# A change to a kernel

A Trainium2 kernel in Tile. Each change is traced through the code before it is run; then its result is given, and at the end why.

## The inputs

From the reference program:

~~~python
kernel_name = 'mk_prb_d2_jaxref_r8_2f1d19'
~~~

The reference program's inputs, by name, type and shape:

~~~text
L0_attn_x: float32 [8, 512, 128]
L0_attn_Wq: float32 [128, 128]
L0_attn_bq: float32 [128]
L0_attn_Wk: float32 [2, 128, 128]
L0_attn_bk: float32 [2, 128]
L0_attn_Wv: float32 [2, 128, 128]
L0_attn_bv: float32 [2, 128]
L0_attn_Wo: float32 [128, 128]
L0_attn_bo: float32 [128]
L0_attn_ln_g: float32 [128]
L0_attn_ln_b: float32 [128]
L0_ffn_router_w: float32 [8, 128]
L0_ffn_router_b: float32 [8]
L0_ffn_expert_w: float32 [8, 128, 128]
L0_ffn_expert_b: float32 [8, 128]
L1_attn_wq: float32 [128, 128]
L1_attn_wk: float32 [128, 128]
L1_attn_wv: float32 [128, 128]
L1_attn_wgq: float32 [128, 64]
L1_attn_wgk: float32 [128, 64]
L1_attn_wgv: float32 [128, 64]
L1_attn_r_out_w: float32 [64, 128]
L1_attn_gate_local_w: float32 [16, 8]
L1_attn_gate_remote_w: float32 [16, 8]
L1_attn_w_out: float32 [128, 128]
L1_ffn_gate_w: float32 [8, 128]
L1_ffn_w1: float32 [8, 128, 512]
L1_ffn_b1: float32 [8, 512]
L1_ffn_w2: float32 [8, 512, 128]
L1_ffn_b2: float32 [8, 128]
~~~

## The kernel

This version passes the check below. Parts that the changes do not touch are left out, as marked.

~~~python
from contextlib import ExitStack
import numpy as np
import concourse.bass as bass
import concourse.tile as tile
from concourse import mybir
from concourse._compat import with_exitstack
F32 = mybir.dt.float32
I32 = mybir.dt.int32
AF = mybir.ActivationFunctionType
ALU = mybir.AluOpType
AX = mybir.AxisListType
PSUM = bass.MemoryType.PSUM
DRAM = bass.MemoryType.DRAM
P = 128
B, N, C = 8, 512, 128
H, D = 16, 8
NT = N // P
E = 8
FF = 512
NFC = FF // P
W = 32
NB = N // W
NLAT = 64
LH, LC = 8, 64
CHUNK = N // NLAT
GB = 4
GT = GB * NT
TILES = (2 * GB * N + E * (P - 1)) // P
NEG = -1.0e30
SCALE = 1.0 / float(np.sqrt(np.float32(D)))
EPS = 1e-5
def _columns(widths):
    at, out = 0, {}
    for name, w in widths:
        out[name] = (at, at + w)
        at += w
    return out, at
_WCOL, _WN = _columns(
# ... lines 39 to 44 left out
_CCOL, _CN = _columns(
# ... lines 46 to 51 left out
def _constants():
    c = np.zeros((P, _CN), np.float32)
    p = np.arange(P)
    def put(name, a):
        lo, hi = _CCOL[name]
        c[: a.shape[0], lo:hi] = a.reshape(a.shape[0], hi - lo)
    put("ident", np.eye(P))
    put("heads", p[:, None] // D == p[None, :] // D)
    put("head16", p[:, None] // D == np.arange(H)[None, :])
    put("head4", (p[:, None] // D) % 4 == np.arange(4)[None, :])
    put("head8", np.arange(LC)[:, None] // D == np.arange(LH)[None, :])
    pair = 2 * np.arange(4)[None, :, None] + (p // NLAT)[:, None, None]
    put("gv", np.arange(LC)[None, None, :] // D == pair)
    i, j = (p % W)[:, None, None], np.arange(2 * W)[None, None, :]
    seen = (j > i) & (j <= i + W) & ((np.arange(NB // 2)[None, :, None] > 0) | (j >= W))
    put("lmask", np.where(seen, 0.0, NEG))
    pos = (np.arange(NT)[None, :] * P + p[:, None])[:, :, None]
    put("rmask", np.where(np.arange(NLAT)[None, None, :] <= pos // CHUNK, 0.0, NEG))
    put("first", np.broadcast_to(E - np.arange(E), (P, NT, E)))
    put("before", p[:, None] < p[None, :])
    put("iota", np.broadcast_to(p, (P, P)))
    put("part4", p[:, None] // NFC)
    put("chunk4", p[:, None] % NFC == np.arange(NFC)[None, :])
    put("token", np.arange(GT)[None, :] * P + p[:, None])
    return c
@with_exitstack
def two_layers_kernel(
    ctx: ExitStack,
    tc: tile.TileContext,
    x: bass.AP,
    wpack: bass.AP,
    cpack: bass.AP,
    bkv: bass.AP,
    router_b: bass.AP,
    expert_w: bass.AP,
    experts_b: bass.AP,
    r_out_w: bass.AP,
    w1: bass.AP,
    w2: bass.AP,
    out: bass.AP,
):
    nc = tc.nc
    const = ctx.enter_context(tc.tile_pool(name="const", bufs=1))
    io = ctx.enter_context(tc.tile_pool(name="io", bufs=2))
    keep = ctx.enter_context(tc.tile_pool(name="keep", bufs=2))
    work = ctx.enter_context(tc.tile_pool(name="work", bufs=2))
    small = ctx.enter_context(tc.tile_pool(name="small", bufs=2))
    dram = ctx.enter_context(tc.tile_pool(name="dram", bufs=4, space=DRAM))
    ps = ctx.enter_context(tc.tile_pool(name="ps", bufs=6, space=PSUM))
    ps_pv = ctx.enter_context(tc.tile_pool(name="ps_pv", bufs=1, space=PSUM))
    def load_x(b):
        t = io.tile([P, NT, C], F32, tag="x", name=f"x_{b}")
        nc.sync.dma_start(t, x[b].rearrange("(t p) c -> p t c", p=P))
        return t
    x_first = load_x(0)
    wsb = const.tile([P, _WN], F32, name="wsb")
    nc.sync.dma_start(wsb, wpack)
    csb = const.tile([P, _CN], F32, name="csb")
    nc.scalar.dma_start(csb, cpack)
    bkv_bc = const.tile([P, 4 * C], F32, name="bkv_bc")
    nc.sync.dma_start(bkv_bc, bkv.partition_broadcast(P))
    rb_bc = const.tile([P, E], F32, name="rb_bc")
    nc.sync.dma_start(rb_bc, router_b.partition_broadcast(P))
    we_sb = const.tile([P, E, C], F32, name="we_sb")
    nc.scalar.dma_start(we_sb, expert_w)
    eb_sb = const.tile([E, 2, C], F32, name="eb_sb")
    nc.sync.dma_start(eb_sb, experts_b)
    ro_sb = const.tile([LC, C], F32, name="ro_sb")
    nc.sync.dma_start(ro_sb, r_out_w)
    def wt(name):
        lo, hi = _WCOL[name]
        return wsb[:, lo:hi]
    def ct(name):
        lo, hi = _CCOL[name]
        return csb[:, lo:hi]
# ... lines 127 to 131 left out
    m_half = const.tile([P, NT], F32, name="m_half")
    nc.gpsimd.memset(m_half, -0.5)
    one = const.tile([P, 1], F32, name="one")
    nc.gpsimd.memset(one, 1.0)
    zero_b = const.tile([P, 1], F32, name="zero_b")
    nc.gpsimd.memset(zero_b, 0.0)
    zero = zero_b[:]
    ones = const.tile([P, P], F32, name="ones")
    nc.gpsimd.memset(ones, 1.0)
    wq0 = const.tile([P, C], F32, name="wq0")
    nc.vector.tensor_add(wq0, wt("q0"), ident)
    wkv0 = const.tile([P, 4, C], F32, name="wkv0")
# ... lines 144 to 149 left out
    bq_half = const.tile([P, 1], F32, name="bq_half")
    nc.vector.tensor_scalar_mul(bq_half, wt("bq"), 0.5)
    smask = const.tile([P, P], F32, name="smask")
    nc.vector.tensor_scalar_mul(smask, ct("heads"), 1.0 / (N * N))
    wgl = const.tile([P, 2, P], F32, name="wgl")
    nc.vector.tensor_scalar_mul(wgl[:, 0], ct("heads"), wt("gl"))
    nc.vector.tensor_scalar_mul(wgl[:, 1], ct("heads"), wt("gr"))
    wo1 = const.tile([P, C], F32, name="wo1")
    nc.vector.tensor_scalar_mul(wo1, wt("o1"), 0.5)
    hm8 = const.tile([LC, LH], F32, name="hm8")
    nc.vector.tensor_scalar_mul(hm8, ct("head8")[:LC], 1.0 / CHUNK)
    gvm = const.tile([P, 4, LC], F32, name="gvm")
# ... lines 162 to 164 left out
    b1r = const.tile([E * NFC, P], F32, name="b1r")
    def mm(o, lhsT, rhs, start=True, stop=True):
        nc.tensor.matmul(o, lhsT, rhs, start=start, stop=stop)
    def bank(name, parts=P):
        return ps.tile([parts, 512], F32, tag="bank", name=name)
# ... lines 170 to 172 left out
    def layernorm(dst, src, name):
        st = small.tile([P, NT, 6], F32, tag="st", name=f"st{name}")
        mv = small.tile([P, NT, 2], F32, tag="mv", name=f"mv{name}")
        for t in range(NT):
            nc.vector.bn_stats(st[:, t, :], src[:, t, :])
        for t in range(NT):
            nc.vector.bn_aggr(mv[:, t, :], st[:, t, :])
        ve = small.tile([P, NT], F32, tag="ve", name=f"ve{name}")
        nc.vector.tensor_scalar_add(ve, mv[:, :, 1], EPS)
        rstd = small.tile([P, NT], F32, tag="rstd", name=f"rstd{name}")
        nc.gpsimd.tensor_tensor(rstd, ve, m_half, ALU.pow)
        for t in range(NT):
            nc.vector.tensor_scalar(
                dst[:, t, :], src[:, t, :], mv[:, t, 0:1], rstd[:, t : t + 1],
                ALU.subtract, ALU.mult,
            )
    def transposed(src, name):
        tp = bank(f"tp{name}")
        for t in range(NT):
            nc.tensor.transpose(tp[:, t * P : (t + 1) * P], src[:, t, :], ident)
        return tp
    def inverse_norm(ss, shape, name):
        y = small.tile(shape, F32, tag="nr", name=f"nr{name}", bufs=1)
        t = small.tile(shape, F32, tag="nt", name=f"nt{name}", bufs=1)
# ... lines 197 to 199 left out
        for _ in range(3):
# ... lines 201 to 205 left out
        rn = small.tile(shape, F32, tag="rn", name=f"rn{name}")
        nc.vector.reciprocal(rn, t)
        return rn
    def gates(xT, wr, bias, name, picks=(None,), g=None):
        lp = bank(f"lp{name}")
        for t in range(NT):
            mm(lp[:, t * E : (t + 1) * E], xT[:, t * P : (t + 1) * P], wr)
        lpv = lp[:, : NT * E].rearrange("p (t e) -> p t e", e=E)
        sh = [P, NT, E]
        lg = small.tile(sh, F32, tag="lg", name=f"lg{name}")
        if bias is None:
            nc.vector.tensor_copy(lg, lpv)
        else:
            nc.vector.tensor_tensor(lg, lpv, bias.unsqueeze(1).to_broadcast(sh), ALU.add)
        def spread(a):
            return a.unsqueeze(2).to_broadcast(sh)
        def top_of(v, k, one_hot=None):
            mx = small.tile([P, NT], F32, tag=f"mx{k}", name=f"mx{k}{name}")
            nc.vector.tensor_reduce(mx, v, AX.X, ALU.max)
            eq = small.tile(sh, F32, tag=f"eq{k}", name=f"eq{k}{name}")
            nc.vector.tensor_tensor(eq, v, spread(mx), ALU.is_equal)
            nc.vector.tensor_tensor(eq, eq, first_pri, ALU.mult)
            pm = small.tile([P, NT], F32, tag=f"pm{k}", name=f"pm{k}{name}")
            nc.vector.tensor_reduce(pm, eq, AX.X, ALU.max)
            if one_hot is None:
                one_hot = small.tile(sh, F32, tag=f"oh{k}", name=f"oh{k}{name}")
            nc.vector.tensor_tensor(one_hot, eq, spread(pm), ALU.is_equal)
            return mx, one_hot
        mx, chosen = top_of(lg, 0, picks[0])
        ex = small.tile(sh, F32, tag="ex", name=f"ex{name}")
        nc.vector.tensor_tensor(ex, lg, spread(mx), ALU.subtract)
        nc.scalar.activation(ex, ex, AF.Exp, bias=zero)
        se = small.tile([P, NT], F32, tag="se", name=f"se{name}")
        nc.vector.tensor_reduce(se, ex, AX.X, ALU.add)
        rs = small.tile([P, NT], F32, tag="rse", name=f"rse{name}")
        nc.vector.reciprocal(rs, se)
        if len(picks) == 2:
            l2 = small.tile(sh, F32, tag="l2", name=f"l2{name}")
            nc.vector.scalar_tensor_tensor(l2, chosen, NEG, lg, ALU.mult, ALU.add)
            _, second = top_of(l2, 1, picks[1])
            both = small.tile(sh, F32, tag="both", name=f"both{name}")
            nc.vector.tensor_add(both, chosen, second)
            chosen = both
        if g is None:
            g = small.tile(sh, F32, tag="g", name=f"g{name}")
        nc.vector.tensor_mul(g, ex, chosen)
        nc.vector.tensor_tensor(g, g, spread(rs), ALU.mult)
        return g
    def gate_rows(g, name):
        gp = bank(f"gp{name}")
        for t in range(NT):
            nc.tensor.transpose(gp[:E, t * P : (t + 1) * P], g[:, t, :], ident)
        gT = keep.tile([E, N], F32, tag="gT", name=f"gT{name}")
        nc.scalar.copy(gT, gp[:E])
        return gT
    def spread_gate(gd, e, name):
        g = keep.tile([P, N], F32, tag="gbc", name=f"gbc{name}_{e}", bufs=4)
        nc.sync.dma_start(g, gd[e].partition_broadcast(P))
        return g
    def softmax(sps, mask, n, name):
        k = 512 // n
        sh = [P, k, n]
        sm = work.tile(sh, F32, tag="sm", name=f"sm{name}")
        nc.vector.tensor_tensor(sm, sps.rearrange("p (k n) -> p k n", n=n), mask, ALU.add)
        mx = small.tile([P, k], F32, tag="amx", name=f"amx{name}")
        nc.vector.tensor_reduce(mx, sm, AX.X, ALU.max)
        pe = work.tile(sh, F32, tag="pe", name=f"pe{name}", bufs=3)
        nc.gpsimd.tensor_tensor(
            pe, sm, mx.unsqueeze(2).to_broadcast(sh), ALU.subtract
        )
        nc.scalar.activation(pe, pe, AF.Exp, bias=zero, scale=SCALE)
        sd = small.tile([P, k], F32, tag="asd", name=f"asd{name}")
        nc.vector.tensor_reduce(sd, pe, AX.X, ALU.add)
        rd = small.tile([P, k], F32, tag="ard", name=f"ard{name}")
        nc.vector.reciprocal(rd, sd)
        pr = work.tile(sh, F32, tag="pr", name=f"pr{name}")
        nc.gpsimd.tensor_tensor(pr, pe, rd.unsqueeze(2).to_broadcast(sh), ALU.mult)
        return pr.rearrange("p k n -> p (k n)").rearrange("p (t q) -> p t q", q=P)
    middle, late = {}, {}
    x_rows = [dram.tile([GB * N, C], F32, tag="xr", name=f"x_rows_{h}", bufs=2) for h in range(B // GB)]
    y_rows = [dram.tile([TILES * P, C], F32, tag="yr", name=f"y_rows_{h}", bufs=2) for h in range(B // GB)]
    picked = [
        keep.tile([P, 2, GT, E], F32, tag="picked", name=f"picked_{h}") for h in range(B // GB)
    ]
    weight = [keep.tile([P, GT, E], F32, tag="weight", name=f"weight_{h}") for h in range(B // GB)]
    places = {}
    def layer0(b):
        nm = f"_{b}"
        x_sb = xs.pop(b)
        xn = work.tile([P, NT, C], F32, tag="tok", name="xn" + nm, bufs=6)
        layernorm(xn, x_sb, "a" + nm)
        yield
        tp = transposed(xn, "a" + nm)
        xT = keep.tile([P, N], F32, tag="xT", name="xT" + nm, bufs=1)
        nc.scalar.copy(xT, tp)
        yield
        kv = work.tile([P, NT, 4 * C], F32, tag="kv", name="kv" + nm, bufs=1)
        for t in range(NT):
            kp = bank(f"kp{nm}_{t}")
            mm(kp, xT[:, t * P : (t + 1) * P], wkv0.rearrange("p k c -> p (k c)"))
            nc.vector.tensor_tensor(kv[:, t, :], kp, bkv_bc, ALU.add)
        kk = kv[:, :, : 2 * C]
        k2 = work.tile([P, NT, 2 * C], F32, tag="k2", name="k2" + nm, bufs=1)
        nc.scalar.activation(k2, kk, AF.Tanh, bias=zero, scale=0.5)
        nc.vector.scalar_tensor_tensor(k2, k2, 1.0, kk, ALU.add, ALU.mult)
        ks = work.tile([P, NT, 2 * C], F32, tag="ks", name="ks" + nm, bufs=1)
        nc.scalar.activation(ks, k2, AF.Square, bias=one[:])
# ... lines 313 to 315 left out
        q2 = work.tile([P, N], F32, tag="tok", name="q2" + nm, bufs=6)
        nc.scalar.activation(q2, qp, AF.Tanh, bias=bq_half[:], scale=0.5)
        qx = work.tile([P, N], F32, tag="tok", name="qx" + nm, bufs=6)
        nc.vector.tensor_scalar_add(qx, qp, wt("bq"))
        nc.vector.scalar_tensor_tensor(q2, q2, 1.0, qx, ALU.add, ALU.mult)
        nc.vector.tensor_scalar_add(q2, q2, 1.0)
        qs = work.tile([P, N], F32, tag="tok", name="qs" + nm, bufs=6)
        nc.scalar.activation(qs, q2, AF.Square, bias=zero)
        yield
        g = gates(xT, wt("r0"), rb_bc[:], "0" + nm)
        yield
        k8 = "p t (h d) -> p (t h) d"
        ss = small.tile([P, NT * 2 * H], F32, tag="ss", name="ss" + nm, bufs=1)
        nc.vector.tensor_reduce(ss, ks.rearrange(k8, d=D), AX.X, ALU.add)
        rk = inverse_norm(ss, [P, NT * 2 * H], "k" + nm)
        nc.vector.scalar_tensor_tensor(
            ks.rearrange(k8, d=D), k2.rearrange(k8, d=D), 1.0,
            rk.unsqueeze(2).to_broadcast([P, NT * 2 * H, D]), ALU.add, ALU.mult,
        )
        gT = gate_rows(g, "0" + nm)
        gd = dram.tile([E, N], F32, tag="gd", name="gd" + nm)
        nc.sync.dma_start(gd, gT)
        yield
        np_ = bank("np" + nm)
        for t in range(NT):
            mm(np_[:, t * H : (t + 1) * H], qs[:, t * P : (t + 1) * P], ct("head16"))
        nq = small.tile([P, NT * H], F32, tag="nq", name="nq" + nm)
# ... lines 343 to 353 left out
        s0 = work.tile([P, C], F32, tag="s0", name="s0" + nm, bufs=1)
        nc.vector.tensor_mul(s0, sp[:, :C], smask)
        s01 = work.tile([P, C], F32, tag="s01", name="s01" + nm, bufs=1)
# ... lines 357 to 359 left out
        for t in range(NT):
            ts = slice(t * P, (t + 1) * P)
            mm(op[:, ts], q2[:, ts], s01)
        o = work.tile([P, NT, C], F32, tag="tok", name="o" + nm, bufs=6)
        nc.vector.tensor_tensor(
# ... lines 365 to 368 left out
        on = work.tile([P, NT, C], F32, tag="tok", name="on" + nm, bufs=6)
        layernorm(on, o, "b" + nm)
        yield
        rp = bank("rp" + nm)
        mm(rp, eb_sb[:, 0, :], gT, stop=False)
        for e in range(E):
            xg = work.tile([P, N], F32, tag="xg", name=f"xg{nm}_{e}")
            eng = nc.gpsimd if e % 2 else nc.vector
            eng.tensor_tensor(xg, xT, spread_gate(gd, e, "0" + nm), ALU.mult)
            mm(rp, we_sb[:, e, :], xg, start=False, stop=False)
            if e == 1:
                tp = transposed(on, "b" + nm)
                oT = work.tile([P, N], F32, tag="tok", name="oT" + nm, bufs=6)
                nc.vector.tensor_scalar(oT, tp, wt("ln_g"), wt("ln_b"), ALU.mult, ALU.add)
            yield
        mm(rp, wt("o0"), oT, start=False)
        rT = work.tile([P, NT, P], F32, tag="tok", name="rT" + nm, bufs=6)
        nc.scalar.activation(
            rT.rearrange("p t n -> p (t n)"), rp, AF.Identity, bias=wt("bo")
        )
        yield
        tp = transposed(rT, "c" + nm)
        x1 = keep.tile([P, NT, C], F32, tag="x1", name="x1" + nm, bufs=B)
        nc.vector.tensor_add(
# ... lines 393 to 395 left out
        xn2 = work.tile([P, NT, C], F32, tag="tok", name="xn2" + nm, bufs=6)
        layernorm(xn2, x1, "d" + nm)
        h, hb = divmod(b, GB)
        nc.sync.dma_start(
            x_rows[h][hb * N : (hb + 1) * N].rearrange("(t p) c -> p t c", p=P), xn2
        )
        yield
        tp = transposed(xn2, "d" + nm)
        x2p = keep.tile([P, W + N], F32, tag="x2p", name="x2p" + nm, bufs=4)
        nc.vector.memset(x2p[:, :W], 0.0)
        nc.scalar.copy(x2p[:, W:], tp)
        x2 = x2p[:, W:]
        yield
        ts = slice(hb * NT, (hb + 1) * NT)
        gates(
            x2, wt("r1"), None, "1" + nm, (picked[h][:, 0, ts], picked[h][:, 1, ts]),
            weight[h][:, ts],
        )
        middle[b] = (x1, x2p)
        yield
    def attention1(b):
        nm = f"_{b}"
# ... lines 418 to 422 left out
        qT = work.tile([P, N], F32, tag="qT", name="qT" + nm, bufs=1)
        nc.scalar.copy(qT, pj)
        qe = work.tile([P, NB, 4, W], F32, tag="qe", name="qe" + nm, bufs=1)
# ... lines 426 to 431 left out
        kT = work.tile([P, W + N], F32, tag="kT", name="kT" + nm, bufs=1)
# ... lines 433 to 437 left out
        pool = work.tile([P, 2, NLAT], F32, tag="pool", name="pool" + nm)
# ... lines 439 to 444 left out
        lq = work.tile([LC, N], F32, tag="lq", name="lq" + nm, bufs=1)
        nc.scalar.copy(lq, pj)
        lke = work.tile([LC, LH, NLAT], F32, tag="lke", name="lke" + nm, bufs=1)
# ... lines 448 to 453 left out
        vw = work.tile([P, 2, 4, C], F32, tag="vw", name="vw" + nm, bufs=1)
        for hf in range(2):
            pj = bank(f"vj{nm}_{hf}")
            for pr in range(4):
                for par in range(2):
# ... lines 459 to 462 left out
                    )
            nc.scalar.copy(vw[:, hf], pj.rearrange("p (a c) -> p a c", c=C))
        yield
        pj = bank("lv" + nm)
        mm(pj[:, :LC], pool[64:].rearrange("p a n -> p (a n)"), ident[64:, 64:])
        lve = work.tile([P, 4, LC], F32, tag="lve", name="lve" + nm, bufs=1)
# ... lines 469 to 471 left out
        gsb = work.tile([P, 2, N], F32, tag="gsb", name="gsb" + nm, bufs=1)
# ... lines 473 to 477 left out
        rem_p = ps_pv.tile([LC, N], F32, tag="pv", name="rem_p" + nm)
        aT = keep.tile([P, N], F32, tag="aT", name="aT" + nm, bufs=2)
        loc = work.tile([P, N], F32, tag="tok", name="loc" + nm, bufs=6)
        pvs = {}
        def scores(u):
            sps = bank(f"sc{nm}_{u}")
            if u < NT:
                mm(sps, lq[:, u * P : (u + 1) * P], lke.rearrange("p h n -> p (h n)"))
                return softmax(
                    sps, rmask[:, u : u + 1, :].to_broadcast([P, LH, NLAT]), NLAT, f"{nm}_{u}"
                )
            hf, r = divmod(u - NT, 4)
            rows = slice(32 * r, 32 * r + 32)
            for j in range(8):
                blk = 8 * hf + j
                mm(
                    sps[:, j * 64 : (j + 1) * 64],
                    qe[rows, blk].rearrange("p h q -> p (h q)"),
                    kT[rows, blk * W : (blk + 2) * W],
                )
            mask = lmask[:, 1:2, :].to_broadcast([P, 8, 2 * W]) if hf else lmask
            return softmax(sps, mask, 2 * W, f"{nm}_{u}")
        def turned(u, pr):
            tp = transposed(pr, f"u{nm}_{u}")
            pT = work.tile([P, 4, P], F32, tag="pT", name=f"pT{nm}_{u}", bufs=3)
            cp = nc.vector.tensor_copy if u % 2 else nc.scalar.copy
            cp(pT.rearrange("p a q -> p (a q)"), tp)
            return pT
        def values(u, pT):
            if u < NT:
                for hp in range(4):
                    mm(
                        rem_p[:, u * P : (u + 1) * P], lve[:, hp, :], pT[:, hp, :],
                        start=hp == 0, stop=hp == 3,
                    )
                if u == NT - 1:
                    rem = work.tile([LC, N], F32, tag="rem", name="rem" + nm, bufs=1)
                    nc.scalar.copy(rem, rem_p)
                    pj = bank("ro" + nm)
                    mm(pj, ro_sb, rem)
                    nc.vector.scalar_tensor_tensor(
                        aT, gsb[:, 1, :], 1.0, pj, ALU.add, ALU.mult
                    )
                return
            hf, r = divmod(u - NT, 4)
            rows = slice(32 * r, 32 * r + 32)
            if r == 0:
                pvs[hf] = ps_pv.tile([P, 2, 4, 4, W], F32, tag="pv", name=f"pv{nm}_{hf}")
            pv = pvs[hf]
            for a in range(4):
                for par in range(2):
                    half = slice(64 * par, 64 * par + 64)
                    mm(
                        pv[rows, par, a].rearrange("p h q -> p (h q)"),
                        vw[half, hf, a, rows], pT[half, a, :],
                    )
            if r < 3:
                return
            lv = loc[:, hf * 256 : (hf + 1) * 256].rearrange(
                "p (a r q) -> p a r q", r=2, q=W
            )
            for par in range(2):
                own = lv[:, :, par, :]
                nc.vector.tensor_scalar_mul(own, pv[:, par, :, 0, :], head4[:, 0:1])
                for hl in range(1, 4):
                    nc.vector.scalar_tensor_tensor(
                        own, pv[:, par, :, hl, :], head4[:, hl : hl + 1], own,
                        ALU.mult, ALU.add,
                    )
# ... lines 547 to 569 left out
    def route(h):
        nm = f"_{h}"
        pick, n2 = picked[h], 2 * GT
        m = small.tile([P, GT, E], F32, tag="m", name="m" + nm, bufs=1)
# ... lines 574 to 581 left out
        run = small.tile([P, 2, half + GT, E], F32, tag="run", name="run" + nm, bufs=1)
        nc.vector.memset(run[:, :, :half], 0.0)
        nc.vector.tensor_copy(run[:, 0, half:], tot[:, : GT * E].rearrange("p (t e) -> p t e", e=E))
        at, step = 0, 1
# ... lines 586 to 591 left out
        ni = small.tile([P, E], I32, tag="ni", name="ni" + nm, bufs=1)
        nc.vector.tensor_scalar_add(ni, run[:, at, half + GT - 1], float(P - 1))
        nc.vector.tensor_single_scalar(ni, ni, 7, ALU.arith_shift_right)
        upto = small.tile([P, 2, 4 + E], F32, tag="upto", name="upto" + nm, bufs=1)
# ... lines 596 to 603 left out
        base = small.tile([P, E], F32, tag="base", name="base" + nm, bufs=1)
        nc.vector.tensor_scalar_mul(base, upto[:, ut, 3 : 3 + E], float(P))
        yield
        past = small.tile([P, TILES, E], F32, tag="past", name="past" + nm, bufs=1)
# ... lines 608 to 612 left out
        own = small.tile([P, TILES], F32, tag="own", name="own" + nm, bufs=1)
        nc.vector.tensor_reduce(own, past, AX.X, ALU.add)
        nc.vector.tensor_scalar_min(own, own, float(E - 1))
        own_i = small.tile([1, TILES], I32, tag="own_i", name="own_i" + nm)
        nc.vector.tensor_copy(own_i, own[:1])
        ek = E * NFC
        oh = small.tile([ek, TILES], F32, tag="oh", name="oh" + nm, bufs=1)
        nc.vector.tensor_scalar(oh, own[:ek], ct("part4")[:ek], None, ALU.is_equal)
        ohk = small.tile([ek, NFC, TILES], F32, tag="ohk", name="ohk" + nm, bufs=1)
# ... lines 622 to 627 left out
        bias = small.tile([P, NFC, TILES], F32, tag="bias", name="bias" + nm)
        nc.scalar.copy(bias, bp[:, : NFC * TILES].rearrange("p (k j) -> p k j", j=TILES))
        yield
        pos = small.tile([P, GT, E], F32, tag="pos", name="pos" + nm, bufs=1)
# ... lines 632 to 639 left out
        both = small.tile(sh, F32, tag="pw", name="pw" + nm, bufs=1)
        nc.vector.tensor_tensor(both, pick, pos.unsqueeze(1).to_broadcast(sh), ALU.mult)
        place = small.tile([P, n2], F32, tag="place", name="place" + nm, bufs=1)
        nc.vector.tensor_reduce(place, both.rearrange("p a t e -> p (a t) e"), AX.X, ALU.add)
        place_i = small.tile([P, n2], I32, tag="place_i", name="place_i" + nm)
        nc.vector.tensor_copy(place_i, place)
        gw = small.tile([P, n2], F32, tag="gw", name="gw" + nm, bufs=1)
        both = small.tile(sh, F32, tag="pw", name="gpw" + nm, bufs=1)
        nc.vector.tensor_tensor(both, pick, weight[h].unsqueeze(1).to_broadcast(sh), ALU.mult)
        nc.vector.tensor_reduce(gw, both.rearrange("p a t e -> p (a t) e"), AX.X, ALU.add)
        ji = small.tile([P, n2], I32, tag="ji", name="ji" + nm, bufs=1)
        nc.vector.tensor_single_scalar(ji, place_i, 7, ALU.arith_shift_right)
        jf = small.tile([P, n2], F32, tag="jf", name="jf" + nm, bufs=1)
        nc.vector.tensor_copy(jf, ji)
        rf = small.tile([P, n2], F32, tag="rf", name="rf" + nm, bufs=1)
        nc.vector.scalar_tensor_tensor(rf, jf, -float(P), place, ALU.mult, ALU.add)
        yield
        inv = bank("inv" + nm)
        for q in range(n2 // NT):
            ts = slice(q * NT, (q + 1) * NT)
            ohr = work.tile([P, NT, P], F32, tag="tok", name=f"ohr{nm}_{q}", bufs=6)
            nc.vector.tensor_tensor(
                ohr, ct("iota").unsqueeze(1).to_broadcast([P, NT, P]),
                rf[:, ts].unsqueeze(2).to_broadcast([P, NT, P]), ALU.is_equal,
            )
            shj = [P, NT, TILES]
            ohj = small.tile(shj, F32, tag="ohj", name=f"ohj{nm}_{q}", bufs=1)
# ... lines 667 to 670 left out
            tw = small.tile([P, 2, NT, TILES], F32, tag="tw", name=f"tw{nm}_{q}", bufs=1)
            t0 = (q * NT) % GT
            nc.gpsimd.tensor_tensor(
                tw[:, 0], ohj, ct("token")[:, t0 : t0 + NT].unsqueeze(2).to_broadcast(shj), ALU.mult
            )
            nc.gpsimd.tensor_tensor(
                tw[:, 1], ohj, gw[:, ts].unsqueeze(2).to_broadcast(shj), ALU.mult
            )
            for t in range(NT):
                mm(
                    inv[:, : 2 * TILES].rearrange("p (a j) -> p a j", j=TILES),
                    ohr[:, t], tw[:, :, t],
                    start=q == 0 and t == 0, stop=q == n2 // NT - 1 and t == NT - 1,
                )
            yield
        token_i = small.tile([P, TILES], I32, tag="token_i", name="token_i" + nm)
        nc.vector.tensor_copy(token_i, inv[:, :TILES])
        scale = small.tile([P, TILES], F32, tag="scale", name="scale" + nm)
        nc.vector.tensor_copy(scale, inv[:, TILES : 2 * TILES])
        places[h] = (place_i, token_i, scale, bias, own_i)
        yield
    QUAD, AHEAD = 4, 2
    def experts1(h):
        nm = f"_{h}"
        place_i, token_i, scale, bias, own_i = places[h]
        ws, xgs, xts, hts = {}, {}, {}, {}
        def fetch(j):
            if j % QUAD == 0:
                n = min(QUAD, TILES - j)
                _, regs = nc.values_load_multi_w_load_instructions(
                    own_i[0:1, j : j + n], engines=(mybir.EngineType.SP,), min_val=0, max_val=E - 1,
                    skip_runtime_bounds_check_because="a count of experts, held under E on the chip",
                )
                fetch.regs = regs
            w = work.tile([P, 2 * FF], F32, tag="w12", name=f"w12{nm}_{j}", bufs=AHEAD + 1)
            e = bass.ds(fetch.regs[j % QUAD], 1)
            nc.sync.dma_start(w[:, :FF], w1[e].rearrange("e p f -> (e p) f"))
            nc.sync.dma_start(
                w[:, FF:].rearrange("p (k c) -> p k c", c=C),
                w2[e].rearrange("e (k p) c -> p (e k) c", p=P),
            )
            ws[j] = w
        def gather(q):
            js = range(q * QUAD, min((q + 1) * QUAD, TILES))
            if not len(js):
                return
            xg = work.tile([P, QUAD, C], F32, tag="xgt", name=f"xgt{nm}_{q}", bufs=2)
            for a, j in enumerate(js):
                nc.gpsimd.indirect_dma_start(
                    xg[:, a], None, x_rows[h],
                    bass.IndirectOffsetOnAxis(ap=token_i[:, j : j + 1], axis=0),
                )
            xgs[q] = xg
        def turn(q):
            if q not in xgs:
                return
            xg = xgs.pop(q)
            n = min(QUAD, TILES - q * QUAD)
            tp = bank(f"tpx{nm}_{q}")
            for a in range(n):
                nc.tensor.transpose(tp[:, a * P : (a + 1) * P], xg[:, a], ident)
            xt = work.tile([P, QUAD * P], F32, tag="xt", name=f"xt{nm}_{q}", bufs=2)
            nc.scalar.copy(xt[:, : n * P], tp[:, : n * P])
            xts[q] = xt
# ... lines 735 to 741 left out
        for j in range(TILES + 1):
            if j < TILES:
# ... lines 744 to 755 left out
                ht = work.tile([P, NFC, P], F32, tag="ht", name=f"ht{nm}_{j}", bufs=2)
# ... lines 757 to 762 left out
            if j:
# ... lines 764 to 771 left out
                if a == 0:
                    ys = work.tile([P, QUAD, C], F32, tag="ys", name=f"ys{nm}_{q}", bufs=2)
# ... lines 774 to 781 left out
    def output(b):
        nm = f"_{b}"
# ... lines 784 to 786 left out
        yg = work.tile([P, 2, NT, C], F32, tag="yg", name="yg" + nm, bufs=1)
        for a in range(2):
            for t in range(NT):
                col = a * GT + hb * NT + t
                nc.gpsimd.indirect_dma_start(
                    yg[:, a, t], None, y_rows[h],
                    bass.IndirectOffsetOnAxis(ap=place_i[:, col : col + 1], axis=0),
                )
        yield
        nc.gpsimd.tensor_tensor(yg[:, 0], yg[:, 0], yg[:, 1], ALU.add)
        nc.gpsimd.tensor_tensor(x1, x1, yg[:, 0], ALU.add)
        nc.sync.dma_start(out[b].rearrange("(t p) c -> p t c", p=P), x1)
        yield
    def load_next(b):
        xs[b] = load_x(b)
        yield
    xs = {0: x_first}
    plan = []
    def put(stage, arg, steps, begin, end):
        plan.append((stage, arg, steps, begin, end))
    L0, A1 = 56.0, 78.0
    for b in range(B):
        if b:
            put(load_next, b, 1, (b - 1) * L0, (b - 1) * L0 + 1)
        put(layer0, b, 21, b * L0, (b + 1) * L0 + 12)
        put(attention1, b, 21, L0 + 14 + b * A1, L0 + 14 + (b + 1) * A1 + 6)
    F0, F1 = GB * L0 + 14, B * L0 + 14
    put(route, 0, 14, F0, F0 + 20)
    put(experts1, 0, 2 * TILES + 2, F0 + 20, F1)
    put(route, 1, 14, F1, F1 + 20)
    put(experts1, 1, 2 * TILES + 2, F1 + 20, L0 + 14 + B * A1 - 10)
    for b in range(B):
        done = max(L0 + 14 + (b + 1) * A1 + 6, F1 if b < GB else L0 + 14 + B * A1 - 10) + 2
        put(output, b, 3, done, done + 20)
    events = sorted(
        (begin + (k + 0.5) / steps * (end - begin), n, k)
        for n, (_, _, steps, begin, end) in enumerate(plan)
        for k in range(steps)
    )
    running = {n: stage(arg) for n, (stage, arg, _, _, _) in enumerate(plan)}
    for _, n, k in events:
        last = k == plan[n][2] - 1
        if n in running and next(running[n], "done") == "done":
            del running[n]
        elif last:
            for _ in running.pop(n):
                pass
_OUTS = [((B, N, C), "float32")]
def _laid_out(i):
    np_ = {k: np.asarray(v) for k, v in i.items()}
    parts = {
        "q0": np_["L0_attn_Wq"].T,
        "kv0": np.concatenate([w.T for n in ("Wk", "Wv") for w in np_["L0_attn_" + n]], 1),
        "o0": np_["L0_attn_Wo"].T,
        "r0": np_["L0_ffn_router_w"].T,
        "q1": np_["L1_attn_wq"],
        "k1": np_["L1_attn_wk"],
        "v1": np_["L1_attn_wv"],
        "gq": np_["L1_attn_wgq"],
        "gkv": np.concatenate([np_["L1_attn_wgk"], np_["L1_attn_wgv"]], 1),
        "o1": np_["L1_attn_w_out"],
        "r1": np_["L1_ffn_gate_w"].T,
        "bq": np_["L0_attn_bq"].reshape(P, 1),
        "bo": np_["L0_attn_bo"].reshape(P, 1),
        "ln_g": np_["L0_attn_ln_g"].reshape(P, 1),
        "ln_b": np_["L0_attn_ln_b"].reshape(P, 1),
        "gl": np_["L1_attn_gate_local_w"].reshape(P, 1),
        "gr": np_["L1_attn_gate_remote_w"].reshape(P, 1),
        "b1": np_["L1_ffn_b1"].reshape(E * NFC, P).T,
    }
    return {
        "x": np_["L0_attn_x"],
        "wpack": np.concatenate([parts[n] for n in _WCOL], 1),
        "cpack": _constants(),
        "bkv": np.concatenate([np_["L0_attn_bk"].reshape(-1), np_["L0_attn_bv"].reshape(-1)]),
        "router_b": np_["L0_ffn_router_b"],
        "expert_w": np_["L0_ffn_expert_w"].transpose(2, 0, 1),
        "experts_b": np.stack([np_["L0_ffn_expert_b"], np_["L1_ffn_b2"]], 1),
        "r_out_w": np_["L1_attn_r_out_w"],
        "w1": np_["L1_ffn_w1"],
        "w2": np_["L1_ffn_w2"],
    }
def kernel(**inputs):
# ... lines 870 to 873 left out
    arrays, args = {}, []
    for name, a in _laid_out(inputs).items():
        a = np.ascontiguousarray(a)
        arrays[f"in_{name}_dram"] = a
        args.append(nc.dram_tensor(f"in_{name}_dram", a.shape, mybir.dt.from_np(a.dtype), kind="ExternalInput").ap())
    for i, (shape, dtype) in enumerate(_OUTS):
        dt = mybir.dt.from_np(np.dtype(dtype))
        args.append(nc.dram_tensor(f"out_{i}_dram", shape, dt, kind="ExternalOutput").ap())
# ... lines 882 to 886 left out
~~~

## The check

Each version is built for the chip and then run in the instruction-level simulator with its race detector on. The run must end, and the outputs must be finite and agree with the reference within bounds. A version can fail by a data race, a semaphore race, a deadlock, NaN or inf, wrong values, a read of memory that it has not written, or a refusal by the build. The simulator fills memory that was never written with NaN and refuses most reads of bytes that still belong to an earlier tile. Tile gives a tile its slot at its first write; tiles of one tag take their slots in the order in which the code first writes them, while other ready work may be reordered; a deadlock over slots is found when the kernel is built.

## Change 1, to the kernel above

~~~diff
--- before.py
+++ after.py
@@ -74,6 +74,205 @@
     put("chunk4", p[:, None] % NFC == np.arange(NFC)[None, :])
     put("token", np.arange(GT)[None, :] * P + p[:, None])
     return c
+class Op:
+    __slots__ = (
+        "engine", "emit", "uses", "time", "delay", "rank", "after", "before", "start", "end",
+        "missing", "opens", "claims", "index", "follows",
+    )
+class Recorder:
+    AHEAD = 60.0
+    ENGINES = {"tensor": "PE", "vector": "DVE", "scalar": "ACT", "gpsimd": "POOL", "sync": "SP"}
+    def __init__(self, nc):
+        self.nc = nc
+        self.ops, self.seen, self.tiles = [], {}, {}
+        self.stage = (0.0, 0.0)
+        self.marks = []
+        for name in self.ENGINES:
+            setattr(self, name, _Engine(self, name))
+    def begin(self, start, end):
+        self.marks.append((len(self.ops), start, end))
+    def add(self, engine, emit, writes, reads, time, delay):
+        op = Op()
+        op.engine, op.emit, op.time, op.delay = engine, emit, time, delay
+        op.index, op.follows = len(self.ops), None
+        op.uses = [(a, True) for a in writes] + [(a, False) for a in reads]
+        self.ops.append(op)
+    @staticmethod
+    def _box(ap):
+        t = ap.tensor
+        pairs = [tuple(p) for p in ap.ap]
+        if getattr(ap, "space", None) == DRAM or str(ap.space).endswith(bass.MemoryType.DRAM):
+            lo = ap.offset
+            return t, 0, 1, lo, lo + sum((n - 1) * s for s, n in pairs) + 1
+        pitch = int(np.prod(list(t.shape)[1:]))
+        p0, lo = divmod(ap.offset, pitch)
+        return t, p0, p0 + pairs[0][1], lo, lo + sum((n - 1) * abs(s) for s, n in pairs[1:]) + 1
+    def _links(self):
+        bounds = [m[0] for m in self.marks] + [len(self.ops)]
+        for (at, start, end), stop in zip(self.marks, bounds[1:]):
+            total = sum(op.time for op in self.ops[at:stop]) or 1.0
+            done = 0.0
+            for op in self.ops[at:stop]:
+                op.rank = start + (end - start) * done / total
+                done += op.time
+        log = {}
+        for op in self.ops:
+            op.after, op.before, op.opens = {}, [], []
+            if op.follows:
+                op.after[op.follows.index] = op.follows
+            for ap, write in op.uses:
+                t, p0, p1, lo, hi = self._box(ap)
+                past = log.setdefault(t.name, [])
+                if not past and getattr(t, "tag", None) is not None:
+                    op.opens.append(t)
+                kept = []
+                for entry in past:
+                    other, w, q0, q1, l, h = entry
+                    if (write or w) and other is not op and p0 < q1 and q0 < p1 and lo < h and l < hi:
+                        op.after[other.index] = other
+                        if write and p0 <= q0 and q1 <= p1 and lo <= l and h <= hi:
+                            continue
+                    kept.append(entry)
+                kept.append((op, write, p0, p1, lo, hi))
+                log[t.name] = kept
+                if getattr(t, "tag", None) is not None:
+                    users = self.tiles.setdefault(t.name, [t, []])[1]
+                    if not users or users[-1] is not op:
+                        users.append(op)
+        for op in self.ops:
+            for other in op.after.values():
+                other.before.append(op)
+    def order(self):
+        self._links()
+        slots, holders = {}, {}
+        for t, users in self.tiles.values():
+            slots.setdefault(t.tag, [0.0] * (t.tag_meta.bufs or 1))
+        left = {name: len(users) for name, (t, users) in self.tiles.items()}
+        uses = {}
+        for name, (t, users) in self.tiles.items():
+            for op in users:
+                uses.setdefault(op.index, []).append(t)
+        promised = {}
+        for op in self.ops:
+            op.claims = list(op.opens)
+            for t in op.opens:
+                if t._space == PSUM:
+                    for user in self.tiles[t.name][1]:
+                        op.claims += [c for c in user.opens if c not in op.claims]
+        queues = {}
+        for op in sorted(self.ops, key=lambda op: (op.rank, op.index)):
+            for t in op.opens:
+                if t._space != PSUM:
+                    queues.setdefault(t.tag, []).append(t.name)
+        at_head = {tag: 0 for tag in queues}
+        by_rank = sorted(self.ops, key=lambda op: (op.rank, op.index))
+        oldest = 0
+        free = dict.fromkeys(("PE", "DVE", "ACT", "POOL", "SP"), 0.0)
+        ready = {e: [] for e in free}
+        for op in self.ops:
+            op.missing = len(op.after)
+            op.start, op.end = 0.0, None
+            if not op.missing:
+                ready[op.engine].append(op)
+        out = []
+        while len(out) < len(self.ops):
+            best = None
+            while by_rank[oldest].end is not None:
+                oldest += 1
+            limit = by_rank[oldest].rank + self.AHEAD
+            for e, ops in ready.items():
+                pick = None
+                for op in ops:
+                    if op.rank > limit:
+                        continue
+                    at = op.start
+                    for t in op.claims:
+                        if t.name in promised:
+                            if t in op.opens:
+                                at = max(at, promised[t.name])
+                        elif slots[t.tag] and (
+                            t.tag not in queues or queues[t.tag][at_head[t.tag]] == t.name
+                        ):
+                            at = max(at, min(slots[t.tag]))
+                        else:
+                            at = None
+                            break
+                    if at is None:
+                        continue
+                    key = (max(at, free[e]), op.rank, op.index)
+                    if pick is None or key < pick[0]:
+                        pick = (key, op)
+                if pick is not None and (best is None or pick[0] < best[0]):
+                    best = pick
+            if best is None:
+                raise RuntimeError("no instruction can begin: too few buffers")
+            (at, _, _), op = best
+            e = op.engine
+            ready[e].remove(op)
+            for t in op.claims:
+                if t.name not in promised:
+                    promised[t.name] = min(slots[t.tag])
+                    slots[t.tag].remove(promised[t.name])
+                    if t.tag in queues:
+                        at_head[t.tag] += 1
+            op.start, op.end = at, at + op.time
+            free[e] = op.end
+            for t in uses.get(op.index, ()):
+                left[t.name] -= 1
+                holders[t.name] = max(holders.get(t.name, 0.0), op.end + op.delay)
+                if not left[t.name]:
+                    slots[t.tag].append(holders[t.name])
+            for other in op.before:
+                lag = 0.0 if other.engine == e and op.delay < 1.0 else op.delay
+                other.start = max(other.start, op.end + lag)
+                other.missing -= 1
+                if not other.missing:
+                    ready[other.engine].append(other)
+            out.append(op)
+        return out
+    def emit(self, tc):
+        order = self.order()
+        self.span = max(op.end for op in order)
+        with tc.manual_schedule():
+            for op in order:
+                op.emit()
+class _Engine:
+    def __init__(self, recorder, name):
+        self._r, self._name = recorder, name
+    def __getattr__(self, method):
+        r, name = self._r, self._name
+        call = getattr(getattr(r.nc, name), method)
+        def record(*args, **kwargs):
+            aps = [a for a in (*args, *kwargs.values()) if isinstance(a, bass.AP)]
+            aps += [
+                a.ap for a in (*args, *kwargs.values()) if isinstance(a, bass.IndirectOffsetOnAxis)
+            ]
+            time, delay = _duration(name, method, aps)
+            r.add(r.ENGINES[name], lambda: call(*args, **kwargs), aps[:1], aps[1:], time, delay)
+        return record
+def _duration(engine, method, aps):
+    def free(ap):
+        return int(np.prod(list(ap.shape)[1:]))
+    out = free(aps[0])
+    if "dma" in method:
+        size = 4e-6 * int(np.prod(list(aps[0].shape)))
+        return (1.0, 2.4) if engine == "gpsimd" else (0.07, 2.2 + 5.0 * size)
+    if engine == "tensor":
+        if method == "transpose":
+            return 0.11, 0.2
+        return 2 * max(0.00084 * free(aps[2]), 0.05 + 0.00047 * free(aps[1])), 0.2
+    n = max([out] + [free(a) for a in aps[1:2]])
+    if engine == "scalar":
+        return (0.18 if method == "copy" else 0.27) + 0.00083 * n, 0.08
+    if engine == "gpsimd":
+        if n < 8:
+            return 1.05, 0.08
+        return 0.05 + 0.0022 * n, 0.08
+    if method == "reciprocal":
+        return 0.15 + 0.0062 * n, 0.06
+    sbuf = all(bass.MemoryType.PSUM not in str(a.space) for a in aps)
+    fast = sbuf and method in ("tensor_scalar", "tensor_scalar_mul", "tensor_scalar_add", "tensor_copy", "memset")
+    return 0.155 + (0.00055 if fast else 0.00104) * n, 0.06
 @with_exitstack
 def two_layers_kernel(
     ctx: ExitStack,
@@ -90,7 +289,8 @@
     w2: bass.AP,
     out: bass.AP,
 ):
-    nc = tc.nc
+    nc = Recorder(tc.nc)
+    nc.begin(0.0, 0.0)
     const = ctx.enter_context(tc.tile_pool(name="const", bufs=1))
     io = ctx.enter_context(tc.tile_pool(name="io", bufs=2))
     keep = ctx.enter_context(tc.tile_pool(name="keep", bufs=2))
@@ -259,7 +459,7 @@
         nc.scalar.copy(gT, gp[:E])
         return gT
     def spread_gate(gd, e, name):
-        g = keep.tile([P, N], F32, tag="gbc", name=f"gbc{name}_{e}", bufs=4)
+        g = keep.tile([P, N], F32, tag="gbc", name=f"gbc{name}_{e}", bufs=3)
         nc.sync.dma_start(g, gd[e].partition_broadcast(P))
         return g
     def softmax(sps, mask, n, name):
@@ -292,7 +492,7 @@
     def layer0(b):
         nm = f"_{b}"
         x_sb = xs.pop(b)
-        xn = work.tile([P, NT, C], F32, tag="tok", name="xn" + nm, bufs=6)
+        xn = work.tile([P, NT, C], F32, tag="xn", name="xn" + nm, bufs=1)
         layernorm(xn, x_sb, "a" + nm)
         yield
         tp = transposed(xn, "a" + nm)
@@ -313,13 +513,13 @@
         yield
         qp = bank("qp" + nm)
         mm(qp, wq0, xT)
-        q2 = work.tile([P, N], F32, tag="tok", name="q2" + nm, bufs=6)
+        q2 = work.tile([P, N], F32, tag="q2", name="q2" + nm, bufs=1)
         nc.scalar.activation(q2, qp, AF.Tanh, bias=bq_half[:], scale=0.5)
-        qx = work.tile([P, N], F32, tag="tok", name="qx" + nm, bufs=6)
+        qx = work.tile([P, N], F32, tag="qx", name="qx" + nm, bufs=1)
         nc.vector.tensor_scalar_add(qx, qp, wt("bq"))
         nc.vector.scalar_tensor_tensor(q2, q2, 1.0, qx, ALU.add, ALU.mult)
         nc.vector.tensor_scalar_add(q2, q2, 1.0)
-        qs = work.tile([P, N], F32, tag="tok", name="qs" + nm, bufs=6)
+        qs = work.tile([P, N], F32, tag="qs", name="qs" + nm, bufs=1)
         nc.scalar.activation(qs, q2, AF.Square, bias=zero)
         yield
         g = gates(xT, wt("r0"), rb_bc[:], "0" + nm)
@@ -360,29 +560,29 @@
         for t in range(NT):
             ts = slice(t * P, (t + 1) * P)
             mm(op[:, ts], q2[:, ts], s01)
-        o = work.tile([P, NT, C], F32, tag="tok", name="o" + nm, bufs=6)
+        o = work.tile([P, NT, C], F32, tag="xn", name="o" + nm, bufs=1)
         nc.vector.tensor_tensor(
             o.rearrange("p t (h d) -> p (t h) d", d=D),
             op.rearrange("p (h d) -> p h d", d=D),
             rq.unsqueeze(2).to_broadcast([P, NT * H, D]), ALU.mult,
         )
-        on = work.tile([P, NT, C], F32, tag="tok", name="on" + nm, bufs=6)
+        on = work.tile([P, NT, C], F32, tag="qx", name="on" + nm, bufs=1)
         layernorm(on, o, "b" + nm)
         yield
         rp = bank("rp" + nm)
         mm(rp, eb_sb[:, 0, :], gT, stop=False)
         for e in range(E):
-            xg = work.tile([P, N], F32, tag="xg", name=f"xg{nm}_{e}")
+            xg = work.tile([P, N], F32, tag=f"xg{e % 2}", name=f"xg{nm}_{e}", bufs=1)
             eng = nc.gpsimd if e % 2 else nc.vector
             eng.tensor_tensor(xg, xT, spread_gate(gd, e, "0" + nm), ALU.mult)
             mm(rp, we_sb[:, e, :], xg, start=False, stop=False)
             if e == 1:
                 tp = transposed(on, "b" + nm)
-                oT = work.tile([P, N], F32, tag="tok", name="oT" + nm, bufs=6)
+                oT = work.tile([P, N], F32, tag="oT", name="oT" + nm, bufs=1)
                 nc.vector.tensor_scalar(oT, tp, wt("ln_g"), wt("ln_b"), ALU.mult, ALU.add)
             yield
         mm(rp, wt("o0"), oT, start=False)
-        rT = work.tile([P, NT, P], F32, tag="tok", name="rT" + nm, bufs=6)
+        rT = work.tile([P, NT, P], F32, tag="qs", name="rT" + nm, bufs=1)
         nc.scalar.activation(
             rT.rearrange("p t n -> p (t n)"), rp, AF.Identity, bias=wt("bo")
         )
@@ -393,7 +593,7 @@
             x1.rearrange("p t c -> p (t c)"), x_sb.rearrange("p t c -> p (t c)"), tp
         )
         yield
-        xn2 = work.tile([P, NT, C], F32, tag="tok", name="xn2" + nm, bufs=6)
+        xn2 = work.tile([P, NT, C], F32, tag="oT", name="xn2" + nm, bufs=1)
         layernorm(xn2, x1, "d" + nm)
         h, hb = divmod(b, GB)
         nc.sync.dma_start(
@@ -477,7 +677,7 @@
         yield
         rem_p = ps_pv.tile([LC, N], F32, tag="pv", name="rem_p" + nm)
         aT = keep.tile([P, N], F32, tag="aT", name="aT" + nm, bufs=2)
-        loc = work.tile([P, N], F32, tag="tok", name="loc" + nm, bufs=6)
+        loc = work.tile([P, N], F32, tag="loc", name="loc" + nm, bufs=1)
         pvs = {}
         def scores(u):
             sps = bank(f"sc{nm}_{u}")
@@ -499,7 +699,7 @@
             return softmax(sps, mask, 2 * W, f"{nm}_{u}")
         def turned(u, pr):
             tp = transposed(pr, f"u{nm}_{u}")
-            pT = work.tile([P, 4, P], F32, tag="pT", name=f"pT{nm}_{u}", bufs=3)
+            pT = work.tile([P, 4, P], F32, tag=f"pT{u % 2}", name=f"pT{nm}_{u}", bufs=2)
             cp = nc.vector.tensor_copy if u % 2 else nc.scalar.copy
             cp(pT.rearrange("p a q -> p (a q)"), tp)
             return pT
@@ -657,7 +857,7 @@
         inv = bank("inv" + nm)
         for q in range(n2 // NT):
             ts = slice(q * NT, (q + 1) * NT)
-            ohr = work.tile([P, NT, P], F32, tag="tok", name=f"ohr{nm}_{q}", bufs=6)
+            ohr = work.tile([P, NT, P], F32, tag="ohr", name=f"ohr{nm}_{q}", bufs=1)
             nc.vector.tensor_tensor(
                 ohr, ct("iota").unsqueeze(1).to_broadcast([P, NT, P]),
                 rf[:, ts].unsqueeze(2).to_broadcast([P, NT, P]), ALU.is_equal,
@@ -693,22 +893,29 @@
     def experts1(h):
         nm = f"_{h}"
         place_i, token_i, scale, bias, own_i = places[h]
-        ws, xgs, xts, hts = {}, {}, {}, {}
+        ws, xgs, xts, hts, numbers = {}, {}, {}, {}, {}
         def fetch(j):
             if j % QUAD == 0:
                 n = min(QUAD, TILES - j)
-                _, regs = nc.values_load_multi_w_load_instructions(
-                    own_i[0:1, j : j + n], engines=(mybir.EngineType.SP,), min_val=0, max_val=E - 1,
-                    skip_runtime_bounds_check_because="a count of experts, held under E on the chip",
-                )
-                fetch.regs = regs
+                number = own_i[0:1, j : j + n]
+                def load(q=j // QUAD):
+                    _, numbers[q] = tc.nc.values_load_multi_w_load_instructions(
+                        number, engines=(mybir.EngineType.SP,), min_val=0, max_val=E - 1,
+                        skip_runtime_bounds_check_because="a count of experts, held under E on the chip",
+                    )
+                nc.add("SP", load, [], [number], 1.5, 0.0)
+                fetch.last = nc.ops[-1]
             w = work.tile([P, 2 * FF], F32, tag="w12", name=f"w12{nm}_{j}", bufs=AHEAD + 1)
-            e = bass.ds(fetch.regs[j % QUAD], 1)
-            nc.sync.dma_start(w[:, :FF], w1[e].rearrange("e p f -> (e p) f"))
-            nc.sync.dma_start(
-                w[:, FF:].rearrange("p (k c) -> p k c", c=C),
-                w2[e].rearrange("e (k p) c -> p (e k) c", p=P),
-            )
+            first, second = w[:, :FF], w[:, FF:].rearrange("p (k c) -> p k c", c=C)
+            def load_first():
+                e = bass.ds(numbers[j // QUAD][j % QUAD], 1)
+                tc.nc.sync.dma_start(first, w1[e].rearrange("e p f -> (e p) f"))
+            def load_second():
+                e = bass.ds(numbers[j // QUAD][j % QUAD], 1)
+                tc.nc.sync.dma_start(second, w2[e].rearrange("e (k p) c -> p (e k) c", p=P))
+            for move, to in ((load_first, first), (load_second, second)):
+                nc.add("SP", move, [to], [], 0.1, 3.0)
+                nc.ops[-1].follows = fetch.last
             ws[j] = w
         def gather(q):
             js = range(q * QUAD, min((q + 1) * QUAD, TILES))
@@ -801,36 +1008,26 @@
         xs[b] = load_x(b)
         yield
     xs = {0: x_first}
-    plan = []
-    def put(stage, arg, steps, begin, end):
-        plan.append((stage, arg, steps, begin, end))
+    def put(stage, arg, begin, end):
+        nc.begin(begin, end)
+        for _ in stage(arg):
+            pass
     L0, A1 = 56.0, 78.0
     for b in range(B):
         if b:
-            put(load_next, b, 1, (b - 1) * L0, (b - 1) * L0 + 1)
-        put(layer0, b, 21, b * L0, (b + 1) * L0 + 12)
-        put(attention1, b, 21, L0 + 14 + b * A1, L0 + 14 + (b + 1) * A1 + 6)
+            put(load_next, b, (b - 1) * L0, (b - 1) * L0 + 1)
+        put(layer0, b, b * L0, (b + 1) * L0 + 12)
     F0, F1 = GB * L0 + 14, B * L0 + 14
-    put(route, 0, 14, F0, F0 + 20)
-    put(experts1, 0, 2 * TILES + 2, F0 + 20, F1)
-    put(route, 1, 14, F1, F1 + 20)
-    put(experts1, 1, 2 * TILES + 2, F1 + 20, L0 + 14 + B * A1 - 10)
+    put(route, 0, F0, F0 + 20)
+    put(route, 1, F1, F1 + 20)
+    for b in range(B):
+        put(attention1, b, L0 + 14 + b * A1, L0 + 14 + (b + 1) * A1 + 6)
+    put(experts1, 0, F0 + 20, F1)
+    put(experts1, 1, F1 + 20, L0 + 14 + B * A1 - 10)
     for b in range(B):
         done = max(L0 + 14 + (b + 1) * A1 + 6, F1 if b < GB else L0 + 14 + B * A1 - 10) + 2
-        put(output, b, 3, done, done + 20)
-    events = sorted(
-        (begin + (k + 0.5) / steps * (end - begin), n, k)
-        for n, (_, _, steps, begin, end) in enumerate(plan)
-        for k in range(steps)
-    )
-    running = {n: stage(arg) for n, (stage, arg, _, _, _) in enumerate(plan)}
-    for _, n, k in events:
-        last = k == plan[n][2] - 1
-        if n in running and next(running[n], "done") == "done":
-            del running[n]
-        elif last:
-            for _ in running.pop(n):
-                pass
+        put(output, b, done, done + 20)
+    nc.emit(tc)
 _OUTS = [((B, N, C), "float32")]
 def _laid_out(i):
     np_ = {k: np.asarray(v) for k, v in i.items()}
~~~

### Trace

1. The diff in order.
   - `Op`, `Recorder`, `_Engine`, `_duration`: engine calls become records. `_links` finds overlaps, `order` makes a list schedule with its own slot model, and `emit` replays it inside `tc.manual_schedule()`.
   - `nc = Recorder(tc.nc)`: every engine call goes through it.
   - Tags: `gbc` 4 to 3 slots. `tok` (6 slots) is split into `xn`, `q2`, `qx`, `qs`, `oT`, `loc`, `ohr`, one slot each. `xg` becomes `xg0`/`xg1`, and `pT` (3) becomes `pT0`/`pT1`, two each.
   - `experts1`: the register load and the two weight DMAs become closures with `follows`.
   - The tail: stages are recorded whole, in a new order, with rank spans, then `nc.emit(tc)`.

2. Closures. Does a late call see the wrong variable? `record` keeps its own `args`. `load` takes `q=j // QUAD` as a default, and `number` is local to one call of `fetch`. `load_first` and `load_second` use `j`, `first` and `second` of their own call. For j=5 they read `numbers[1][1]`, and `follows` is the load recorded at j=4, so `numbers[1]` exists before the move. The weights `w1` and `w2` are inputs nobody writes, so the empty read list loses no edge. Closed.

3. Recording order. `experts1` reads `places[h]` when its stage starts. `route(0)` and `route(1)` are recorded earlier, and both follow all eight `layer0` stages, which fill `picked` and `weight`. `attention1(b)` comes after `layer0(b)` has set `middle[b]`. Each buffer is recorded as written before it is read. Closed.

4. Space. `tok` held 6 x 2 KiB = 12 KiB per partition. The new tags hold 7 x 2 KiB = 14 KiB, `pT` adds 2 KiB, `gbc` gives back 2 KiB, and `xg` stays at 4 KiB. Net growth is 2 KiB. PSUM is unchanged: 6 banks for `bank`, and `pv` is [P,2,4,4,32] fp32 = 4096 bytes = 2 banks, 8 in all, which the Trainium skill's page "PSUM — Partial Sum Buffer" gives as the whole. The SBUF total cannot be formed from the printed lines.

5. Shared single-slot tags. Is `o` under tag `xn` stuck behind `xn`? `xn` is last read by `transposed(xn, ...)`, which feeds `xT`, long before `o`. `qx` ends at the `q2` combine, before `on`. `qs` ends at `np_`, before `rT`. `oT` ends at the last matmul into `rp`, before `xn2`. None of these pairs needs both tiles alive. Closed.

6. The `pv` tag, one slot for `rem_p`, `pv_0` and `pv_1`. Can `pv_0` take the slot before `rem_p`? Its matmuls need `pT_4` to `pT_7`, and of these `pT_4` or `pT_5` comes first. With two slots per parity, `pT_4` needs `pT_0` released or `pT_2` released, and both are read only by matmuls into `rem_p`. The same count covers u=8 after u=4 and the next batch after u=8. The parity split closes this question as long as the slot model matches what is emitted.

7. Does it match? A PSUM tile is claimed only by its opener:
   `if not past and getattr(t, "tag", None) is not None: op.opens.append(t)`.
   That is the first user in recorded order. In `order`, slots are tested only by `for t in op.claims`, and `op.claims = list(op.opens)` plus, for PSUM, the opens of that tile's users. Is every other user made to follow the opener? Between users of a tile, edges are added only where `p0 < q1 and q0 < p1 and lo < h and l < hi`, an overlap of the boxes that `_box` gives. A second writer whose box is disjoint gets neither an edge nor a claim.

8. Hand run on `scores(u)` for u=4. The bank `sc_4` is written by eight matmuls, with boxes 0-64, 64-128, ..., 448-512. j=0 opens `sc_4`, and its claims are `sc_4` and `sm_4`, because the user `tensor_tensor(sm, sps...)` opens `sm_4`. j=1..7 read `qe[rows, blk]` and `kT[...]`, have empty claims and no edge to j=0. Once `qe` and `kT` are written and the rank limit admits them, they are ready.

9. When is j=0 held back? `sm` has two slots and a queue in rank order, so `sm_6` waits for `sm_4` to be consumed, and `queues[t.tag][at_head[t.tag]] == t.name` fails for later units. For u=6..11, j=0 then has `at = None` while j=1..7 have the key `(free[PE], rank, index)`. The scheduler takes them whenever no lower-ranked PE work is ready at that time. The softmax chain crosses DVE, POOL and ACT for several microseconds per unit, while the PE part of one unit is roughly 8 x 0.16 + 4 x 0.11 + 8 x 0.13, under 3 us, against a batch span of 78. PE gaps are therefore expected, above all in the early batches before `experts1` begins at rank 258.

10. Does `AHEAD = 60.0` stop it? `attention1(b)` spans 84 units of rank. With its projections done, the window reaches a large part of u=4..11, and several of those banks can be opened ahead. The limit only bounds how many.

11. What is emitted? For `sc_6`, `sc_7`, `sc_8` and on, the real first write is j=1, and Tile gives the slot at first write. The model still counts these banks as free, since `slots[t.tag].remove(...)` runs only at the opener. It can then promise the six banks to `tp`, `lp`, `kp` and others. The early `sc` banks cannot be evacuated until j=0 is emitted, and j=0 waits on the `sm` queue, which advances through `tp` banks that `transposed` needs. Once six real banks are held by tiles whose remaining users stand later in the fixed order, the next first write waits for a release that lies behind it. The order is manual, so no rescheduling helps.

12. Other sites with the same gap: `transposed` and `gates` (t=1..3 unclaimed), and `layernorm`, where `bn_stats(st[:, 1, :], ...)` of the next batch can go as soon as `x` is loaded while `st[:, 0]` waits its turn in `st`. With two `st` slots this one may survive. The PSUM case, with up to eight score banks against six, is the tight one.

13. Accumulation under reordering. Could `start` of u=1 into `rem_p` clear the bits of u=0 midway? hp=1 of u=0 becomes ready at hp=0's end with no lag on the same engine, and its lower rank wins the tie. Only a late piece of `lve` could break this, and its writers are partly left out. A lesser risk.

14. Weighing. Closures, recording order, tag pairs and the `pv` order close. The slot model does not bind non-openers to the opener, so the emitted order can hold more tiles of a tag than there are slots. That fault is met while the kernel is being built, before any value is computed. The exact order depends on estimated times and on omitted lines, so it is likely rather than proven. The forecast is a deadlock over slots.

Verdict before the run: it deadlocks (chance of passing: 30 in 100).

### Result

The version deadlocked.

~~~text
DeadlockException: Deadlock detected!
Tile gbc0_1_4_263 (needed by I-2948, InstDMACopy from kernel.py::251) is waiting for a slot of tag 'gbc' of pool 'keep' (bufs=3); all of that tag's slots are held by gbc0_1_0_253, gbc0_1_2_259, gbc0_1_3_261.
Tile sc_0_8_1045 (needed by I-2827, InstMatmult from kernel.py::251) is waiting for a slot of tag 'bank' of pool 'ps' (bufs=6); all of that tag's slots are held by rp_1_251, sc_0_2_988, sc_0_4_1006, sc_0_5_1015, sc_0_6_1026, sc_0_7_1036.
If the tiles on a line above must be live at the same time, raise bufs= for their tag or give some of them another tag.
  line 1079, in kernel: with _tile.TileContext(nc) as tc:
~~~

## Trying a fix

Steps 7, 8 and 11 found it: `_links` ties users of a tile by bytes alone. Hence `sc_0_4` to `sc_0_7`, with `sc_0_2` and `rp_1`, hold all six banks while I-2827 needs `sc_0_8`; `gbc0_1_4` (I-2948, three slots) likely waits behind. Every user must follow its opener.

~~~diff
--- before.py
+++ after.py
@@ -138,4 +138,8 @@
                 if getattr(t, "tag", None) is not None:
                     users = self.tiles.setdefault(t.name, [t, []])[1]
+                    if users and users[0] is not op:
+                        op.after[users[0].index] = users[0]
+                    if write and t._space == PSUM and op.engine == "PE":
+                        op.after.update({u.index: u for u in users if u.engine == "PE" and u is not op})
                     if not users or users[-1] is not op:
                         users.append(op)
~~~

No user can precede the op that claims the slot, so the emitted order never holds more tiles of a tag than it has slots. Chaining the PE writes of one PSUM tile also keeps a `start` in `rem_p` from clearing another unit's open sum (step 13). All edges run forward in recorded order, and no space is added. Risks: `order` may now find no instruction that can begin, or registers and left-out lines may hide a second fault. Chance of passing: 66 in 100.

The patched version passed the check.

The pass is the simulator's; the patched version was not run on a chip. It cures the fault and gives up the freedom to open a tile with a later-recorded user. The PSUM clause adds more order than this deadlock needs: PE writes to disjoint parts of one PSUM tile now keep recorded order. Its edges keep the groups of `rem_p` apart, but no run tested that clause alone, so none shows that `rem_p` needed it. `gbc` as a consequence was inferred.

## Why change 1 failed

A fixed order is sure to keep within the slots only if the model's claim falls no later than the real first write, where Tile gives the slot; that rule comes from Tile, and the byte test from `_links`. Before the change, instructions were not replayed under `tc.manual_schedule()`, so no separate slot model had to match Tile's. Tying every user to `users[0]` restores the match without raising `bufs=`.

On a chip. The build stops while the instructions are being ordered, so no program exists and nothing reaches a chip.

The trace in hindsight. The trace's forecast was right. Steps 7, 8 and 11 decided it.

Step 9 is false in its costs: "roughly 8 x 0.16 + 4 x 0.11 + 8 x 0.13, under 3 us". By `_duration`, a score matmul for u of 4 or more costs 2 x (0.05 + 0.00047 x 128) = 0.22 and a value matmul 2 x 0.00084 x 128 = 0.215, so a unit takes about 3.9. The argument about PE gaps survives.

Step 12's PSUM case is supported: five score banks plus `rp_1` fill the six. Its `st` case stays open, since no run isolates it. Step 13's "Only a late piece of `lve` could break this" is false: before the patch nothing tied u=1 to u=0, so if u=1 began first, the lower rank of u=0 could put its `start` between two matmuls of u=1. Step 13's accumulation risk was never reached in the failing run, where the build stopped; the patched version orders those matmuls, but its pass does not show that the risk was real. Steps 9 and 11 guessed the timing, and step 13 leaned on left-out writers of `lve`.

To carry over. When a hand-made schedule models tile slots and replays in fixed order, check that the model claims each tile's slot no later than the first of its users in the emitted order, counting writers of disjoint parts that share no overlap edge.
